# A change to a kernel

A Trainium2 kernel in raw Bass. Each change is traced through the code before it is run; then its result is given, and at the end why.

## The inputs

From the reference program:

~~~python
kernel_name = 'mk_vit_tower_cls_d1_tok_img1024_r4_01a92c'
~~~

The reference program's inputs, by name, type and shape:

~~~text
x: float32 [16, 96, 96, 3]
cls_tok: float32 [1, 1, 256]
L0_tok_W_proj: float32 [256, 768]
L0_tok_b_proj: float32 [256]
L0_tok_pos_emb: float32 [36, 256]
L0_attn_Wq: float32 [256, 256]
L0_attn_Wk: float32 [256, 256]
L0_attn_Wv: float32 [256, 256]
L0_attn_Wo: float32 [256, 256]
L0_attn_bo: float32 [256]
L0_attn_betas: float32 [1, 4, 1, 1]
L0_attn_mem: float32 [4, 64, 64]
L0_attn_z: float32 [4, 64, 1]
L0_ffn_ln_gamma: float32 [256]
L0_ffn_ln_beta: float32 [256]
L0_ffn_router_w: float32 [8, 256]
L0_ffn_w12: float32 [8, 2048, 256]
L0_ffn_w3: float32 [8, 256, 1024]
~~~

## The kernel

This version passes the check below. Parts that the changes do not touch are left out, as marked.

~~~python
from contextlib import ExitStack
import numpy as np
import concourse.bass as bass
from concourse import mybir
F32 = mybir.dt.float32
F32R = mybir.dt.float32r
BF16 = mybir.dt.bfloat16
U32 = mybir.dt.uint32
ALU = mybir.AluOpType
ACT = mybir.ActivationFunctionType
AX_X = mybir.AxisListType.X
P = 128
D = 256
KD = D // P
IMAGES, SIDE, PATCH, CHANNELS = 16, 96, 16, 3
NPATCH = (SIDE // PATCH) ** 2
S = NPATCH + 1
T = IMAGES * S
KE = PATCH * PATCH * CHANNELS // P
IMG_PER_GROUP = P // S
G_ROWS = IMG_PER_GROUP * S
GROUPS = -(-T // G_ROWS)
ROWS = [min(G_ROWS, T - g * G_ROWS) for g in range(GROUPS)]
HEADS, HD = 4, 64
HALF = T // 2
EXPERTS, TOPK = 8, 2
F = 1024
FC = F // P
CAP = -(-T * TOPK * 5 // (4 * EXPERTS))
CW = 192
TAIL = CW - P
PAIRS = EXPERTS // 2
EPS = 1e-5
W12_PARTS = 4
W12_PART = KD * 2 * F // W12_PARTS
FAR = 4096.0
MASKED = -3.0e38
def vit_tower(nc, xT, wpT, pos_cls, bias_rows, wqkvoT, bo, betas, mem_diag, z4, gamma, beta, routerT, w12T, w3T,
              c_mask, c_before, c_ident, c_slots, c_token, c_base, c_head, out):
    with ExitStack() as ctx:
        def sb(name, shape, dt=F32):
            return ctx.enter_context(nc.sbuf_tensor(name, shape, dt))
        def sem(name):
            return ctx.enter_context(nc.semaphore(name))
        bank = [ctx.enter_context(nc.psum_tensor(f"bank{i}", [P, 512], F32)) for i in range(8)]
# ... lines 46 to 70 left out
        def split_buffers(b):
            return [sb(f"{n}_{b}", [P, size], F32R) for n, size in
                    (("w12_hi", KD * 2 * F), ("w12_lo", KD * 2 * F), ("w3_hi", FC * D), ("w3_lo", FC * D))]
        w_split = [split_buffers(0)]
        dense = ExitStack()
        def sb1(name, shape, dt=F32):
            return dense.enter_context(nc.sbuf_tensor(name, shape, dt))
# ... lines 78 to 83 left out
        before = sb1("before", [G_ROWS, G_ROWS])
# ... lines 85 to 88 left out
        def in_x_space(rows, a, b, c):
            start = x_taken[0]
            x_taken[0] += a * b * c
            return x_flat[0:rows, start:start + a * b * c].rearrange("p (a b c) -> p a b c", a=a, b=b)
# ... lines 93 to 106 left out
        TP = GROUPS * G_ROWS
        WP, XG = KE * D, KE * G_ROWS
# ... lines 109 to 249 left out
        def cols(g):
            return slice(g * G_ROWS, g * G_ROWS + ROWS[g])
        WIDE = [(m, n) for n in range(2) for m in range(2)]
        QK = [(0, 0), (0, 1), (1, 0), (1, 1), (0, 2), (0, 3), (1, 2), (1, 3)]
        QK_BANK = (6, 7, 0, 1)
        def half(n):
            return slice(n * HALF, (n + 1) * HALF)
        S_BANK = ((0, 1), (2, 3))
        PT_BANK = 4
        PV_BANK, WO_BANK = 5, 6
        ROUTER_BANK = 7
        PLACE_BANK = 3
# ... lines 262 to 307 left out
        def _(pe):
            E_BANK, T_BANK, V_BANK = (0, 1), (2, 3), (4, 5)
            def embed(g):
                R = ROWS[g]
# ... lines 312 to 324 left out
            def turn_hn(g):
                R = ROWS[g]
                if g == 0:
                    pe.wait_ge(in_ident, 16)
                pe.wait_ge(hn_done, g + 1)
                if g >= 2:
                    pe.wait_ge(hnT_lo_done, g - 1)
                for k in range(KD):
                    tr = pe.transpose(bank[T_BANK[g % 2]][:, k * P:k * P + R], hn[0:R, g, k * P:(k + 1) * P], ident[0:R, 0:R])
                tr.then_inc(hnT_in_psum, 1)
# ... lines 335 to 368 left out
                if t < GROUPS:
                    embed(t)
                if t >= GROUPS:
                    query_key(2 * (t - GROUPS))
                    query_key(2 * (t - GROUPS) + 1)
                if 1 <= t <= GROUPS:
                    turn_hn(t - 1)
                if t >= 2:
                    value(t - 2)
            for u in range(4, 8):
                query_key(u)
            def memory_den():
                pe.wait_ge(v_done, GROUPS)
                for g in range(GROUPS):
                    R = ROWS[g]
                    for m in range(2):
                        if g == 0 or cols(g - 1).stop <= HALF < cols(g).stop:
                            pe.wait_ge(sq_done, (1 if g == 0 else 3) + m)
                        mm = pe.matmul(bank[4][0:R, g * HEADS:(g + 1) * HEADS], sqT[:, m, cols(g)], z_sb[:, m, :],
                                       start=(m == 0), stop=(m == 1))
                mm.then_inc(den_in_psum, 1)
            def memory_turn():
                pe.wait_ge(den_done, 1)
                for g in range(GROUPS):
                    R = ROWS[g]
                    b, c = g // (GROUPS // 2), g % (GROUPS // 2) * G_ROWS
                    tr = pe.transpose(bank[4 + b][0:2 * HEADS, c:c + R],
                                      den_split[0:R, g, :, :].bitcast(F32).rearrange("p s h -> p (s h)"), ident[0:R, 0:R])
                tr.then_inc(denT_in_psum, 1)
            def memory():
                pe.wait_ge(denT_done, 2)
                for n, (m, hf) in enumerate(WIDE):
                    if n == 0:
                        pe.wait_ge(k_done, 4)
                    if n >= 2:
                        pe.wait_ge(mem_done, n - 1)
                    pe.matmul(bank[4 + n % 2][:, 0:HALF], head_rows_r[:, m, :], denT[:, half(hf)], start=True, stop=True)
                    pe.matmul(bank[6 + n % 2][:, 0:HALF], mem_bd[:, m, :], sqT[:, m, half(hf)],
                              start=True, stop=True).then_inc(mem_in_psum, 1)
            def score(g):
                R = ROWS[g]
                if g >= 2:
                    pe.wait_ge(exp_done, g - 1)
                for hh in range(2):
                    pe.matmul(bank[S_BANK[g % 2][hh]][0:R, 0:2 * R].rearrange("p (h c) -> p h c", h=2), ident_bf[:, 0:R],
                              mask_bf[:, 0:R].unsqueeze(1).broadcast_to([G_ROWS, 2, R]), start=True, stop=False, skip_group_check=True)
                for hd in range(HEADS):
                    rows = slice(HD * (hd % 2), HD * (hd % 2) + HD)
                    mm = pe.matmul(bank[S_BANK[g % 2][hd % 2]][0:R, (hd // 2) * R:(hd // 2 + 1) * R], qT[rows, hd // 2, cols(g)],
                                   kT[rows, hd // 2, cols(g)], start=False, stop=True, skip_group_check=True)
                mm.then_inc(s_in_psum, 1)
            def turn_probs(g):
                R = ROWS[g]
                pe.wait_ge(pn_done, g + 1)
                if g == 0:
                    pe.wait_ge(mem_done, 4)
                if g >= 1:
                    pe.wait_ge(pT_done, g)
                for hd in range(HEADS):
                    tr = pe.transpose(bank[PT_BANK][0:R, hd * R:(hd + 1) * R], probs[0:R, g % 2, hd, 0:R], ident[0:R, 0:R])
                tr.then_inc(pT_in_psum, 1)
            def attend(g):
                R = ROWS[g]
                pe.wait_ge(pT_done, g + 1)
                if g >= 1:
                    pe.wait_ge(ao_done, g)
                for hd in range(HEADS):
                    rows = slice(HD * (hd % 2), HD * (hd % 2) + HD)
                    mm = pe.matmul(bank[PV_BANK][rows, (hd // 2) * R:(hd // 2 + 1) * R],
                                   v_sb[0:R, g, hd * HD:(hd + 1) * HD], probsT[0:R, g % 2, hd, 0:R], start=True, stop=True)
                mm.then_inc(pv_done, 1)
            def project(g):
                R = ROWS[g]
                pe.wait_ge(ao_done, g + 1)
                if g >= 1:
                    pe.wait_ge(h2_done, g)
                for k in range(2):
                    mm = pe.matmul(bank[WO_BANK][0:R, 0:D], aoT[:, g % 2, k, 0:R], w_sb[:, 3, k, :],
                                   start=(k == 0), stop=(k == 1))
                mm.then_inc(wo_done, 1)
            def turn_xn(g):
                R = ROWS[g]
                pe.wait_ge(xn_done, g + 1)
                if g >= 1:
                    pe.wait_ge(logits_read, g)
                for k in range(KD):
                    tr = pe.transpose(bank[ROUTER_BANK][:, k * P:k * P + R], xn[0:R, g, k * P:(k + 1) * P], ident[0:R, 0:R])
                tr.then_inc(xnT_in_psum, 1)
            def route(g):
                R = ROWS[g]
                pe.wait_ge(xnT_done, g + 1)
                for k in range(KD):
                    mm = pe.matmul(bank[ROUTER_BANK][0:R, 2 * P:2 * P + EXPERTS], xnT[:, g % 2, k, 0:R],
                                   router_sb[:, k, :], start=(k == 0), stop=(k == KD - 1))
                mm.then_inc(logits_in_psum, 1)
            pe.wait_ge(k_done, 4)
            pe.wait_ge(mask_set, 1)
            score(0)
            score(1)
            memory_den()
            score(2)
            memory_turn()
            memory()
            for t in range(GROUPS + 7):
                for lag, stage in ((6, route), (3, turn_probs), (4, project), (5, turn_xn), (0, score), (3, attend)):
                    if 0 <= t - lag < GROUPS and not (stage == score and t - lag < 3):
                        stage(t - lag)
            pe.wait_ge(hot_done, 1)
            for g in range(GROUPS - 1):
                later = GROUPS - 1 - g
                pe.matmul(bank[PLACE_BANK][0:G_ROWS, (g + 1) * EXPERTS:GROUPS * EXPERTS].rearrange("p (g e) -> p g e", e=EXPERTS),
                          ones[:, :], hot[:, g:g + 1, :].broadcast_to([G_ROWS, later, EXPERTS]),
                          start=(g == 0), stop=False, skip_group_check=True)
            pe.wait_ge(hot_done, 2)
            mm = pe.matmul(bank[PLACE_BANK][0:G_ROWS, 0:GROUPS * EXPERTS], before[:, :],
                           hot[:, :, :].rearrange("p g e -> p (g e)"), start=False, stop=True, skip_group_check=True)
            mm.then_inc(count_done, 1)
            def gather(i, b):
                pe.wait_ge(pick_done, 2 * (2 * i + b) + 1)
                for k in range(KD):
                    for part, x in enumerate((xn_hi, xn_lo)):
                        for g in range(GROUPS):
                            if k == 0 and part == 0 and g == GROUPS // 2:
                                pe.wait_ge(pick_done, 2 * (2 * i + b) + 2)
                            R = ROWS[g]
                            mm = pe.matmul(bank[4 + k][:, part * CW:(part + 1) * CW], x[0:R, g, k * P:(k + 1) * P],
                                           pick[0:R, g, :], start=(g == 0), stop=(g == GROUPS - 1))
                    mm.then_inc(gather_done, 1)
            def slot_info(i, b):
                for s in range(2):
                    o = bank[5][:, 2 * CW + 4 * s:2 * CW + 4 * s + 4]
                    for g in range(GROUPS):
                        R = ROWS[g]
                        mm = pe.matmul(o, pick[0:R, g, s * TAIL:s * TAIL + P],
                                       info[0:R, bass.ds(2 * i + b, 1), g, :].rearrange("p o c -> p (o c)"),
                                       start=(g == 0), stop=(g == GROUPS - 1))
                mm.then_inc(slots_in_psum, 1)
            def weights_ready(i, b):
                pe.wait_ge(w12_hi_done, W12_PARTS * (2 * i + b + 1))
                for n in range(2):
                    pe.wait_ge(w12_lo_done[n], W12_PARTS // 2 * (2 * i + b + 1))
            def gate_up(i, b, fc):
                hi, lo = (w.rearrange("p (k f) -> p k f", k=KD) for w in (w_split[b][0][:, :], w_split[b][1][:, :]))
                for part in range(2):
                    n = 2 * (fc % 2) + part
                    pe.wait_ge(summed[n], 4 * (2 * i + b) + fc // 2 + 1)
                    ws = slice(part * F + fc * P, part * F + (fc + 1) * P)
                    both, o = bank[n][:, 0:2 * CW], bank[n][:, 0:CW]
                    for k in range(KD):
                        tokens = xb[:, k, :, :].rearrange("p s c -> p (s c)")
                        if k < KD - 1:
                            pe.matmul(both, hi[:, k, ws], tokens, start=(k == 0), stop=False, skip_group_check=True)
                            pe.matmul(o, lo[:, k, ws], xb[:, k, 0, :], start=False, stop=False, skip_group_check=True)
                        else:
                            pe.matmul(o, lo[:, k, ws], xb[:, k, 0, :], start=False, stop=False, skip_group_check=True)
                            mm = pe.matmul(both, hi[:, k, ws], tokens, start=False, stop=True, skip_group_check=True)
                    mm.then_inc(gu_done, 1)
            def down(e, b, fc, tiles=(0, 1)):
                hi, lo = (w.rearrange("p (f d) -> p f d", f=FC) for w in (w_split[b][2][:, :], w_split[b][3][:, :]))
                if fc == 0:
                    pe.wait_ge(w3_hi_done, e + 1)
                    pe.wait_ge(w3_lo_done, e + 1)
                    for s in tiles:
                        pe.wait_ge(yw_done[s], e + 1)
                pe.wait_ge(hid_hi_done, FC * e + fc + 1)
                pe.wait_ge(hid_lo_done, 4 + FC * e + fc + 1)
                for s in tiles:
                    o = bank[6 + s][:, 0:D]
                    slots = slice(s * TAIL, s * TAIL + P)
                    pe.matmul(o, hid_hi[b][:, fc, slots], hi[:, fc, :], start=(fc == 0), stop=False)
                    pe.matmul(o, hid_hi[b][:, fc, slots], lo[:, fc, :], start=False, stop=False)
                    mm = pe.matmul(o, hid_lo[b][:, fc, slots], hi[:, fc, :], start=False, stop=(fc == FC - 1))
                    if fc == FC - 1:
                        mm.then_inc(y_done, 1)
            def expert(i, b, first=False, last=False):
                pe.wait_ge(xb_done, 2 * (2 * i + b) + 2)
                weights_ready(i, b)
                for fc in range(FC):
                    gate_up(i, b, fc)
                    if fc == 0:
                        slot_info(i, b)
                    if last and fc < FC // 2:
                        down(2 * i + b - 1, 1 - b, 2 * fc)
                        down(2 * i + b - 1, 1 - b, 2 * fc + 1)
                    elif not first and not last and fc % 2 == 1:
                        down(2 * i + b - 1, 1 - b, fc // 2)
                if not last:
                    pe.wait_ge(slots_taken, 2 * i + b + 1)
                    gather(i + b, 1 - b)
                if not first and not last:
                    for fc in range(FC // 2, FC):
                        down(2 * i + b - 1, 1 - b, fc)
            pe.wait_ge(xn_hi_done, GROUPS)
            pe.wait_ge(xn_lo_done, GROUPS)
            gather(0, 0)
            pe.wait_ge(info_done, 1)
            expert(0, 0, first=True)
            with pe.Fori(0, PAIRS - 1) as i:
                expert(i, 1)
                expert(i + 1, 0)
            expert(PAIRS - 1, 1, last=True)
            for s in range(2):
# ... lines 571 to 573 left out
        def _(act):
# ... lines 575 to 577 left out
            def copy_hnT(g):
                R = ROWS[g]
                act.wait_ge(hnT_in_psum, g + 1)
                if g == 0:
                    act.wait_ge(hnT_pad, 1)
                act.activation(hnT_hi[:, :, cols(g)], bank[2 + g % 2][:, 0:2 * P].rearrange("p (k c) -> p k c", k=KD)[:, :, 0:R],
                               ACT.Copy).then_inc(hnT_done, 1)
            def copy_v(g):
                R = ROWS[g]
                act.wait_ge(v_in_psum, g + 1)
                act.activation(v_sb[0:R, g, :], bank[4 + g % 2][0:R, 0:D], ACT.Copy).then_inc(v_done, 1)
            def split_x(g):
                act.wait_ge(in_x[g], 16)
                if g >= 2:
                    act.wait_ge(embed_done, g - 1)
                act.activation(x_hi[g % 2], x_sb[:, g, :, :], ACT.Copy).then_inc(x_hi_done, 1)
            act.wait_ge(in_embed, 16)
            for n in range(2):
                ks = slice(n * KE // 2, (n + 1) * KE // 2)
                act.activation(wp_hi[:, ks, :], wp_sb[:, ks, :], ACT.Copy).then_inc(wp_hi_done, 1)
            split_x(0)
            act.wait_ge(in_w, 16)
            for which in (2, 0, 1):
                act.activation(w_hi[:, which, :, :], w_sb[:, which, :, :], ACT.Copy).then_inc(w_hi_done, 1)
                if which == 2:
                    split_x(1)
            def take_qk(u):
                which, n = QK[u]
                m, hf = WIDE[n]
                to, done = ((qT, q_done), (kT, k_done))[which]
                act.wait_ge(qk_in_psum, u + 1)
                act.activation(to[:, m, half(hf)], bank[QK_BANK[u % 4]][:, 0:HALF], ACT.Copy).then_inc(done, 1)
            def exp_q(n):
                m, hf = WIDE[n]
                act.wait_ge(qneg_done, n + 1)
                act.activation(qneg[:, m, half(hf)], qneg[:, m, half(hf)], ACT.Exp).then_inc(qexp_done, 1)
            for t in range(GROUPS + 2):
                if t + 2 < GROUPS:
                    split_x(t + 2)
                if 1 <= t <= GROUPS:
                    copy_hnT(t - 1)
                if t >= 2:
                    copy_v(t - 2)
                if t >= GROUPS:
                    take_qk(2 * (t - GROUPS))
                    take_qk(2 * (t - GROUPS) + 1)
            act.wait_ge(in_attn, 96)
            act.activation(gate[:, :], gate[:, :], ACT.Exp, scale=-1.0).then_inc(gate_exp, 1)
            exp_q(0)
            exp_q(1)
            take_qk(4)
            take_qk(5)
            take_qk(6)
            take_qk(7)
            exp_q(2)
            exp_q(3)
            def split_w12(i, b, parts):
                for n in parts:
                    if n == 0:
                        act.wait_ge(w12_in[b], 16 * i + 16)
                    piece = slice(n * W12_PART, (n + 1) * W12_PART)
                    act.activation(w_split[b][0][:, piece], w12[b][:, piece], ACT.Copy).then_inc(w12_hi_done, 1)
            def softmax(t):
                R = ROWS[t]
                act.wait_ge(max_done, t + 1)
                if t >= 2:
                    act.wait_ge(pT_in_psum, t - 1)
                for hd in range(HEADS):
                    a = act.activation(probs[0:R, t % 2, hd, 0:R], bank[S_BANK[t % 2][hd % 2]][0:R, (hd // 2) * R:(hd // 2 + 1) * R], ACT.Exp,
                                       bias=negmax[0:R, t, hd:hd + 1], accum_out=psums[0:R, t, hd:hd + 1])
                a.then_inc(exp_done, 1)
            def copy_probsT(g):
                R = ROWS[g]
                act.wait_ge(pT_in_psum, g + 1)
                if g >= 2:
                    act.wait_ge(pv_done, g - 1)
                act.activation(probsT[0:R, g % 2, :, 0:R], bank[PT_BANK][0:R, 0:HEADS * R].rearrange("p (h c) -> p h c", h=HEADS),
                               ACT.Copy).then_inc(pT_done, 1)
            def split_xn(g):
                R = ROWS[g]
                act.wait_ge(xn_done, g + 1)
                act.activation(xn_hi[0:R, g, :], xn[0:R, g, :], ACT.Copy).then_inc(xn_hi_done, 1)
            def copy_xnT(g):
                R = ROWS[g]
                act.wait_ge(xnT_in_psum, g + 1)
                if g >= 2:
                    act.wait_ge(logits_in_psum, g - 1)
                act.activation(xnT[:, g % 2, :, 0:R], bank[ROUTER_BANK][:, 0:2 * P].rearrange("p (k c) -> p k c", k=KD)[:, :, 0:R],
                               ACT.Copy).then_inc(xnT_done, 1)
            softmax(0)
            softmax(1)
            act.wait_ge(denT_in_psum, 1)
            first = GROUPS // 2 * G_ROWS
            act.activation(denT[:, 0:first], bank[4][0:2 * HEADS, 0:first], ACT.Copy).then_inc(denT_done, 1)
            act.activation(denT[:, first:T], bank[5][0:2 * HEADS, 0:T - first], ACT.Copy).then_inc(denT_done, 1)
            for n in range(len(WIDE)):
                act.wait_ge(mem_in_psum, n + 1)
                if n >= 2:
                    act.wait_ge(mem_done, n - 1)
                act.activation(memgate[:, n % 2, :], bank[4 + n % 2][:, 0:HALF], ACT.Copy).then_inc(memgate_done, 1)
            for t in range(GROUPS + 7):
                for lag, stage in ((6, split_xn), (1, softmax), (5, copy_xnT), (2, copy_probsT)):
                    if 0 <= t - lag < GROUPS and not (stage == softmax and t - lag < 2):
                        stage(t - lag)
                if t < W12_PARTS:
                    split_w12(0, 0, (t,))
            act.wait_ge(gap_done, 1)
            act.activation(e1[:, :], gap[:, :], ACT.Exp).then_inc(e1_done, 1)
            W12_STEPS = (0, 2, 4, 6)
            def take_tokens(i, b):
                for k in range(KD):
                    act.wait_ge(gather_done, 2 * (2 * i + b) + k + 1)
                    act.activation(xb[:, k, :, :], bank[4 + k][:, 0:2 * CW].rearrange("p (b c) -> p b c", b=2),
                                   ACT.Copy).then_inc(xb_done, 1)
            def outputs(i, b):
                act.wait_ge(slots_done, 2 * i + b + 1)
                for s in range(2):
                    act.wait_ge(y_done, 2 * (2 * i + b) + s + 1)
                    act.wait_ge(yw_free[2 * b + s], i + 1)
                    act.activation(yw[2 * b + s], bank[6 + s][:, 0:D], ACT.Copy,
                                   scale=w_slot[b][:, s:s + 1]).then_inc(yw_done[s], 1)
            def expert(i, b, first=False, last=False):
                for fc in range(FC + 3):
                    if fc < FC:
                        for part in range(2):
                            n = 2 * (fc % 2) + part
                            act.wait_ge(gu_done, 2 * FC * (2 * i + b) + 2 * fc + part + 1)
                            act.wait_ge(summed[2 * ((fc - 1) % 2) + part], 4 * (2 * i + b) + (fc - 1) // 2 + 2)
                            act.activation(hi_lo[:, part, :], bank[n][:, CW:2 * CW], ACT.Copy).then_inc(hi_lo_out, 1)
                    if fc >= 3:
                        n = fc - 3
                        act.wait_ge(hid_done, FC * (2 * i + b) + n + 1)
                        act.activation(hid_hi[b][:, n, :], hid[:, n % 4, :], ACT.Copy).then_inc(hid_hi_done, 1)
                    if 1 <= fc <= FC:
                        n = fc - 1
                        act.wait_ge(summed[2 * (n % 2)], 4 * (2 * i + b) + n // 2 + 2)
                        act.activation(sg[:, n % 2, :], gate_sum[:, n % 2, :], ACT.Silu).then_inc(silu_done, 1)
                    if not last and fc in W12_STEPS:
                        split_w12(i + b, 1 - b, (W12_STEPS.index(fc),))
                    if not last and fc == FC:
                        take_tokens(i + b, 1 - b)
                    if last and fc == 4:
                        outputs(i + b - 1, 1 - b)
                if not first and not last:
                    outputs(i + b - 1, 1 - b)
            act.activation(unused[:, :], gap[:, :], ACT.Silu)
            act.wait_ge(h2_stored, 16 * GROUPS)
            take_tokens(0, 0)
            expert(0, 0, first=True)
            with act.Fori(0, PAIRS - 1) as i:
                expert(i, 1)
                expert(i + 1, 0)
            expert(PAIRS - 1, 1, last=True)
            outputs(PAIRS - 1, 1)
        @block.vector
        def _(dve):
            steps = [0]
            def then(ins):
                steps[0] += 1
                ins.then_inc(dve_step, 1)
                dve.wait_ge(dve_step, steps[0])
            dve.memset(minus_half[:, :], -0.5).then_inc(consts_set, 1)
            dve.memset(ones[:, :], 1.0)
            dve.wait_ge(in_ident, 16)
            dve.tensor_copy(ident_bf[:, :], ident[0:G_ROWS, 0:G_ROWS])
            dve.memset(logits[:, :, :], 0.0)
            dve.memset(top[:, :, :], 0.0)
            dve.memset(top_i[:, :, :], 0)
            dve.memset(den[:, :, :], 1.0)
            dve.memset(hot[:, :, :], 0.0)
            then(dve.memset(info[:, :, :, :].bitcast(F32), 0.0))
            def norm1(g):
                R = ROWS[g]
                dve.wait_ge(rstd1_done, g + 1)
                dve.tensor_scalar(hn[0:R, g, :], h[0:R, g, :], mv1[0:R, g, 0:1], rstd1[0:R, g:g + 1],
                                  ALU.subtract, ALU.mult).then_inc(hn_done, 1)
            def split_x(g):
                dve.wait_ge(x_hi_done, g + 1)
                dve.tensor_tensor(x_lo[g % 2], x_sb[:, g, :, :], x_hi[g % 2].bitcast(F32), ALU.subtract).then_inc(x_lo_done, 1)
            def split_hnT(g):
                R = ROWS[g]
                dve.wait_ge(hnT_done, g + 1)
                dve.tensor_tensor(hnT_lo[:, :, cols(g)], bank[2 + g % 2][:, 0:2 * P].rearrange("p (k c) -> p k c", k=KD)[:, :, 0:R],
                                  hnT_hi[:, :, cols(g)].bitcast(F32), ALU.subtract).then_inc(hnT_lo_done, 1)
            dve.memset(hnT_lo[:, :, T:TP].bitcast(F32), 0.0)
            dve.memset(hnT_hi[:, :, T:TP].bitcast(F32), 0.0).then_inc(hnT_pad, 1)
            dve.wait_ge(wp_hi_done, 1)
            dve.tensor_tensor(wp_lo[:, 0:KE // 2, :], wp_sb[:, 0:KE // 2, :], wp_hi[:, 0:KE // 2, :].bitcast(F32),
                              ALU.subtract).then_inc(wp_lo_done[0], 1)
            split_x(0)
            split_x(1)
            for g in range(GROUPS):
                R = ROWS[g]
                dve.wait_ge(embed_done, g + 1)
                if g == 0:
                    dve.wait_ge(pos_done, 1)
                dve.tensor_tensor(h[0:R, g, :], bank[g % 2][0:R, 0:D], pos[0:R, :], ALU.add).then_inc(h_copied, 1)
                dve.wait_ge(h_copied, g + 1)
                then(dve.bn_stats(stats[0:R, g, :], h[0:R, g, :]))
                then(dve.bn_aggr(mv1[0:R, g, :], stats[0:R, g, :]))
                dve.tensor_scalar(var1[0:R, g:g + 1], mv1[0:R, g, 1:2], EPS, None, ALU.add).then_inc(var1_done, 1)
                if g + 2 < GROUPS:
# ... lines 780 to 798 left out
                    dve.wait_ge(qexp_done, n + 1)
                    dve.scalar_tensor_tensor(out=sqT[:, m, half(hf)], in0=qT[:, m, half(hf)], scalar=0.0,
                                             in1=qneg[:, m, half(hf)], op0=ALU.max, op1=ALU.add).then_inc(sq_done, 1)
            def row_max(g):
                R = ROWS[g]
                dve.wait_ge(s_in_psum, g + 1)
                for hh in range(2):
                    max_ins = dve.tensor_reduce(negmax[0:R, g, hh::2], bank[S_BANK[g % 2][hh]][0:R, 0:2 * R].rearrange("p (h c) -> p h c", h=2),
                                                AX_X, ALU.max)
                then(max_ins)
                dve.tensor_scalar(negmax[0:R, g, :], negmax[0:R, g, :], -1.0, None, ALU.mult).then_inc(max_done, 1)
            def memory_den():
                dve.wait_ge(den_in_psum, 1)
                full = (GROUPS - 1) * HEADS
                den2 = den[:, :, :].rearrange("p g h -> p (g h)")
                dve.tensor_scalar(den2[:, 0:full], bank[4][0:G_ROWS, 0:full], 1e-6, None, ALU.add)
                then(dve.tensor_scalar(den2[0:ROWS[-1], full:full + HEADS], bank[4][0:ROWS[-1], full:full + HEADS], 1e-6, None, ALU.add))
                then(dve.reciprocal(den2, den2))
                then(dve.tensor_tensor(den[:, :, :], den[:, :, :], gate[:, :].unsqueeze(1).broadcast_to([G_ROWS, GROUPS, HEADS]), ALU.mult))
                then(dve.tensor_copy(den_split[:, :, 0, :], den[:, :, :]))
                dve.tensor_tensor(den_split[:, :, 1, :], den[:, :, :], den_split[:, :, 0, :].bitcast(F32),
                                  ALU.subtract).then_inc(den_done, 1)
            def memory_part(n, m, hf):
                dve.wait_ge(memgate_done, n + 1)
                dve.tensor_tensor(memT[:, m, half(hf)], bank[6 + n % 2][:, 0:HALF], memgate[:, n % 2, :], ALU.mult).then_inc(mem_done, 1)
            def normalise(g):
                R = ROWS[g]
                dve.wait_ge(exp_done, g + 1)
                then(dve.reciprocal(psums[0:R, g, :], psums[0:R, g, :]))
                then(dve.tensor_tensor(psums[0:R, g, :], psums[0:R, g, :], keep[0:R, :], ALU.mult))
                dve.tensor_tensor(probs[0:R, g % 2, :, 0:R], probs[0:R, g % 2, :, 0:R],
                                  psums[0:R, g, :].unsqueeze(2).broadcast_to([R, HEADS, R]), ALU.mult).then_inc(pn_done, 1)
            def add_memory(g):
                R = ROWS[g]
                dve.wait_ge(pv_done, g + 1)
                if g == 0:
                    dve.wait_ge(mem_done, 4)
                if g >= 2:
                    dve.wait_ge(wo_done, g - 1)
                dve.tensor_tensor(aoT[:, g % 2, :, 0:R], bank[PV_BANK][:, 0:2 * R].rearrange("p (m c) -> p m c", m=2),
                                  memT[:, :, cols(g)], ALU.add).then_inc(ao_done, 1)
            def residual(g):
                R = ROWS[g]
                dve.wait_ge(wo_done, g + 1)
                dve.wait_ge(h_bo_done, g + 1)
                dve.tensor_tensor(h2[0:R, g, :], bank[WO_BANK][0:R, 0:D], h[0:R, g, :], ALU.add).then_inc(h2_done, 1)
                dve.wait_ge(h2_done, g + 1)
                then(dve.bn_stats(stats[0:R, g, :], h2[0:R, g, :]))
                then(dve.bn_aggr(mv2[0:R, g, :], stats[0:R, g, :]))
                dve.tensor_scalar(var2[0:R, g:g + 1], mv2[0:R, g, 1:2], 1.0 + EPS, EPS * EPS, ALU.mult, ALU.add).then_inc(var2_done, 1)
            def norm2(g):
                R = ROWS[g]
                if g == 0:
                    dve.wait_ge(in_ffn, 128)
                then(dve.scalar_tensor_tensor(out=xg[0:R, g, :], in0=h2[0:R, g, :], scalar=mv2[0:R, g, 0:1],
                                              in1=gamma_b[0:R, :], op0=ALU.subtract, op1=ALU.mult))
                dve.wait_ge(rstd2_done, g + 1)
                dve.scalar_tensor_tensor(out=xn[0:R, g, :], in0=xg[0:R, g, :], scalar=rstd2[0:R, g:g + 1],
                                         in1=beta_b[0:R, :], op0=ALU.mult, op1=ALU.add).then_inc(xn_done, 1)
            def rank(g):
                R = ROWS[g]
                dve.wait_ge(logits_in_psum, g + 1)
                dve.tensor_scalar(logits[0:R, g, :], bank[ROUTER_BANK][0:R, 2 * P:2 * P + EXPERTS], 1e4, -1e4,
                                  ALU.min, ALU.max).then_inc(logits_read, 1)
                dve.wait_ge(logits_read, g + 1)
                then(dve.max(top[0:R, g, :], logits[0:R, g, :]))
                then(dve.max_index(top_i[0:R, g, :], top[0:R, g, :], logits[0:R, g, :]))
            def choices(g0, g1):
                R, gs = ROWS[g0], slice(g0, g1)
                then(dve.tensor_copy(top_f[:, gs, :], top_i[:, gs, :]))
                hots = expert_iota[:, :].unsqueeze(1).broadcast_to([G_ROWS, g1 - g0, EXPERTS])
                dve.tensor_tensor(hot0[:, gs, :], hots, top_f[:, gs, 0:1].broadcast_to([G_ROWS, g1 - g0, EXPERTS]), ALU.is_equal)
                then(dve.tensor_tensor(hot1[:, gs, :], hots, top_f[:, gs, 1:2].broadcast_to([G_ROWS, g1 - g0, EXPERTS]), ALU.is_equal))
                dve.tensor_tensor(hot[0:R, gs, :], hot0[0:R, gs, :], hot1[0:R, gs, :], ALU.add).then_inc(hot_done, 1)
            def split_w12(i, b):
                for n in range(W12_PARTS // 2, W12_PARTS):
                    dve.wait_ge(w12_hi_done, W12_PARTS * (2 * i + b) + n + 1)
                    piece = slice(n * W12_PART, (n + 1) * W12_PART)
                    yield dve.tensor_tensor(w_split[b][1][:, piece], w12[b][:, piece], w_split[b][0][:, piece].bitcast(F32),
                                            ALU.subtract).then_inc(w12_lo_done[0], 1)
            def split_w3(i, b):
                dve.wait_ge(w3_in[b], 16 * i + 16)
                dve.tensor_copy(w_split[b][2][:, :], w3[b][:, :]).then_inc(w3_hi_done, 1)
            def choose(i, b, halves=(0, 1)):
                for part in halves:
                    gs = (slice(0, GROUPS // 2), slice(GROUPS // 2, GROUPS))[part]
                    n = gs.stop - gs.start
                    dve.tensor_tensor(pick[:, gs, :], slot_iota[:, :].unsqueeze(1).broadcast_to([G_ROWS, n, CW]),
                                      place[:, bass.ds(2 * i + b, 1), gs].rearrange("p o g -> p (o g)").unsqueeze(2).broadcast_to([G_ROWS, n, CW]),
                                      ALU.is_equal).then_inc(pick_done, 1)
            row_max(0)
            row_max(1)
            memory_den()
            normalise(0)
            normalise(1)
            row_max(2)
            split_w3(0, 0)
            for n, (m, hf) in enumerate(WIDE):
                memory_part(n, m, hf)
            for t in range(GROUPS + 7):
                for lag, stage in ((5, residual), (4, add_memory), (1, row_max), (6, rank), (5, norm2), (2, normalise)):
                    if 0 <= t - lag < GROUPS and not (stage == row_max and t - lag < 3 or stage == normalise and t - lag < 2):
                        stage(t - lag)
                if t == GROUPS + 4:
                    choices(0, GROUPS - 1)
            choices(GROUPS - 1, GROUPS)
            dve.wait_ge(count_done, 1)
            place_gp = place[:, :, :].rearrange("p e g -> p g e")
            then(dve.scalar_tensor_tensor(out=place_gp, in0=bank[PLACE_BANK][0:G_ROWS, 0:GROUPS * EXPERTS].rearrange("p (g e) -> p g e", e=EXPERTS),
                                          scalar=1.0, in1=hot[:, :, :], op0=ALU.add, op1=ALU.mult))
            dve.tensor_scalar(place[:, :, :], place[:, :, :], -1.0, None, ALU.add).then_inc(place_done, 1)
            dve.wait_ge(place_done, 1)
            dve.wait_ge(xn_lo_done, GROUPS)
            choose(0, 0)
            dve.tensor_tensor(gap[:, :], top[:, :, 1], top[:, :, 0], ALU.subtract).then_inc(gap_done, 1)
            dve.wait_ge(e1_done, 1)
            then(dve.tensor_scalar(p0[:, :], e1[:, :], 1.0, 1e-12, ALU.add, ALU.add))
            then(dve.reciprocal(p0[:, :], p0[:, :]))
            then(dve.tensor_tensor(p1[:, :], p0[:, :], e1[:, :], ALU.mult))
            wt_gp = wt[:, :, :].rearrange("p e g -> p g e")
            wt1_gp = wt1[:, :, :].rearrange("p e g -> p g e")
            dve.tensor_tensor(wt_gp, hot0[:, :, :], p0[:, :].unsqueeze(2).broadcast_to([G_ROWS, GROUPS, EXPERTS]), ALU.mult)
            then(dve.tensor_tensor(wt1_gp, hot1[:, :, :], p1[:, :].unsqueeze(2).broadcast_to([G_ROWS, GROUPS, EXPERTS]), ALU.mult))
            then(dve.tensor_tensor(wt[:, :, :], wt[:, :, :], wt1[:, :, :], ALU.add))
            dve.tensor_copy(info[:, :, :, 0], token_info[:, :].unsqueeze(1).broadcast_to([G_ROWS, EXPERTS, GROUPS]))
            then(dve.tensor_copy(info[:, :, :, 1], wt[:, :, :]))
            dve.tensor_tensor(info[:, :, :, 2], wt[:, :, :], info[:, :, :, 1].bitcast(F32), ALU.subtract).then_inc(info_done, 1)
            def take_slots(i, b):
                dve.wait_ge(slots_in_psum, 2 * i + b + 1)
                dve.tensor_copy(slot_raw[b][:, :, :], bank[5][:, 2 * CW:2 * CW + 8].rearrange("p (n c) -> p n c", c=4)).then_inc(slots_taken, 1)
            def slots(i, b):
                dve.wait_ge(yw_free[2 * b + 1], i + 1)
                dve.wait_ge(slots_taken, 2 * i + b + 1)
                dve.tensor_tensor(w_slot[b][:, :], slot_raw[b][:, :, 1], slot_raw[b][:, :, 2], ALU.add)
                dve.tensor_tensor(slot_token[b][:, :], slot_raw[b][:, :, 0], slot_base[:, :], ALU.add).then_inc(slots_done, 1)
            def expert(i, b, first=False, last=False):
                pieces = None if last else split_w12(i + b, 1 - b)
                for fc in range(FC + 4):
                    if 2 <= fc <= FC + 1:
                        n = fc - 2
                        dve.wait_ge(hid_lo_done, FC * (2 * i + b) + n + 1)
                        dve.wait_ge(silu_done, FC * (2 * i + b) + n + 1)
                        dve.wait_ge(summed[2 * (n % 2) + 1], 4 * (2 * i + b) + n // 2 + 2)
                        dve.tensor_tensor(hid[:, n % 4, :], sg[:, n % 2, :], up_sum[:, n % 4, :], ALU.mult).then_inc(hid_done, 1)
                    if fc >= 4:
                        n = fc - 4
                        dve.wait_ge(hid_hi_done, FC * (2 * i + b) + n + 1)
                        dve.tensor_tensor(hid_lo[b][:, n, :], hid[:, n % 4, :], hid_hi[b][:, n, :].bitcast(F32),
                                          ALU.subtract).then_inc(hid_lo_done, 1)
                    if fc < FC:
                        for part, total in enumerate((gate_sum[:, fc % 2, :], up_sum[:, fc % 4, :])):
                            n = 2 * (fc % 2) + part
                            dve.wait_ge(hi_lo_out, 2 * FC * (2 * i + b) + 2 * fc + part + 1)
                            dve.tensor_tensor(total, bank[n][:, 0:CW], hi_lo[:, part, :], ALU.add).then_inc(summed[n], 1)
                    if fc == 1:
                        if not first:
                            dve.wait_ge(yw_done[1], 2 * i + b)
                            split_w3(i, b)
                    if fc == 1:
                        take_slots(i, b)
                    if fc == (3 if last else 4) and not first:
                        slots(i + b - 1, 1 - b)
                    if not last:
                        if fc in (2, 3):
                            choose(i + b, 1 - b, (fc - 2,))
                        if fc in ((5, 7) if first else (FC, FC + 2)):
                            next(pieces)
            expert(0, 0, first=True)
            with dve.Fori(0, PAIRS - 1) as i:
                expert(i, 1)
                expert(i + 1, 0)
            expert(PAIRS - 1, 1, last=True)
            slots(PAIRS - 1, 1)
        @block.gpsimd
        def _(pool):
            pool.wait_ge(wp_hi_done, 2)
            pool.tensor_tensor(wp_lo[:, KE // 2:KE, :], wp_sb[:, KE // 2:KE, :], wp_hi[:, KE // 2:KE, :].bitcast(F32),
                               ALU.subtract).then_inc(wp_lo_done[1], 1)
            pool.wait_ge(in_pos, 32)
            pool.tensor_tensor(pos[:, :], pos[:, :], bias[:, :], ALU.add).then_inc(pos_done, 1)
            pool.wait_ge(consts_set, 1)
            for g in range(GROUPS):
                R = ROWS[g]
                if g < 3:
                    pool.wait_ge(w_hi_done, g + 1)
                    which = (2, 0, 1)[g]
                    pool.tensor_tensor(w_lo[:, which, :, :], w_sb[:, which, :, :], w_hi[:, which, :, :].bitcast(F32),
                                       ALU.subtract).then_inc(w_lo_done, 1)
                pool.wait_ge(var1_done, g + 1)
                pool.tensor_tensor(rstd1[0:R, g:g + 1], var1[0:R, g:g + 1], minus_half[0:R, :], ALU.pow).then_inc(rstd1_done, 1)
            pool.wait_ge(in_attn, 96)
            for g in range(GROUPS):
                R = ROWS[g]
                pool.wait_ge(hn_done, g + 1)
                pool.tensor_tensor(h[0:R, g, :], h[0:R, g, :], bo_b[0:R, :], ALU.add).then_inc(h_bo_done, 1)
            def split_w12(e, n, done=w12_lo_done[1]):
                pool.wait_ge(w12_hi_done, W12_PARTS * e + n + 1)
                piece = slice(n * W12_PART, (n + 1) * W12_PART)
                pool.tensor_tensor(w_split[e % 2][1][:, piece], w12[e % 2][:, piece], w_split[e % 2][0][:, piece].bitcast(F32),
                                   ALU.subtract).then_inc(done, 1)
            def split_w3(e):
                pool.wait_ge(w3_hi_done, e + 1)
                pool.tensor_tensor(w_split[e % 2][3][:, :], w3[e % 2][:, :], w_split[e % 2][2][:, :].bitcast(F32),
                                   ALU.subtract).then_inc(w3_lo_done, 1)
            def split_xn(g):
                R = ROWS[g]
                pool.wait_ge(xn_hi_done, g + 1)
                pool.tensor_tensor(xn_lo[0:R, g, :], xn[0:R, g, :], xn_hi[0:R, g, :].bitcast(F32), ALU.subtract).then_inc(xn_lo_done, 1)
            for n in range(W12_PARTS):
                split_w12(0, n, w12_lo_done[n < W12_PARTS // 2])
            for t in range(GROUPS + 1):
                if t < GROUPS:
                    R = ROWS[t]
                    pool.wait_ge(var2_done, t + 1)
                    pool.tensor_tensor(rstd2[0:R, t:t + 1], var2[0:R, t:t + 1], minus_half[0:R, :], ALU.pow).then_inc(rstd2_done, 1)
                if t >= 1:
                    split_xn(t - 1)
            def scatter(e, s):
                n = 2 * (e % 2) + s
                pool.wait_ge(yw_done[s], e + 2)
                pool.indirect_dma_start(out=out, out_offset=bass.IndirectOffsetOnAxis(ap=slot_token[e % 2][:, s:s + 1], axis=0),
                                        in_=yw[n], in_offset=None, bounds_check=T - 1, oob_is_err=False,
                                        compute_op=ALU.add).then_inc(scattered[n], 16)
            def scatter_end(e, s):
                n = 2 * (e % 2) + s
                pool.wait_ge(scattered[n], 16 * (e // 2) + 16)
                pool.sem_inc(yw_free[n], 1)
# ... lines 1026 to 1043 left out
    before = (q[:, None] < q[None, :]).astype(np.float32)
# ... lines 1045 to 1053 left out
def kernel(x, cls_tok, L0_tok_W_proj, L0_tok_b_proj, L0_tok_pos_emb, L0_attn_Wq, L0_attn_Wk, L0_attn_Wv, L0_attn_Wo,
# ... lines 1055 to 1059 left out
    def to_partitions(a, k):
        return a.reshape(k, P, -1).transpose(1, 0, 2)
# ... lines 1062 to 1075 left out
    arrays = [
        tokens.transpose(0, 3, 2, 1),
        to_partitions(np.asarray(L0_tok_W_proj).T, KE),
        np.tile(image_rows, (IMG_PER_GROUP, 1)),
        np.tile(bias_rows, (IMG_PER_GROUP, 1)),
# ... lines 1081 to 1089 left out
    for n, a in enumerate(arrays):
        a = np.ascontiguousarray(a)
        inputs[f"in{n}"] = a
        args.append(nc.dram_tensor(f"in{n}", a.shape, mybir.dt.from_np(a.dtype), kind="ExternalInput").ap())
    args.append(nc.dram_tensor("out", (T, D), F32, kind="ExternalOutput").ap())
# ... lines 1095 to 1098 left out
~~~

## The check

Each version is built for the chip and then run in the instruction-level simulator with its race detector on. The run must end, and the outputs must be finite and agree with the reference within bounds. A version can fail by a data race, a semaphore race, a deadlock, NaN or inf, wrong values, a read of memory that it has not written, or a refusal by the build. The simulator fills memory that was never written with NaN and refuses most reads of bytes that still belong to an earlier tile. The race detector takes semaphore waits and drains, with what follows from them, as order. Queue order serves between TensorE's matmuls and transposes, except in the row-tile case below; on another engine it does not order a compute instruction's write after an earlier compute instruction's read, whatever the distance. It also counts as data races, when nothing orders them, two engines on one PSUM bank and 32-partition quadrant, reads included; two matmuls from different row tiles of one tiling mode into one bank and quadrant; and two Pool instructions in which different Q7 cores both read or both write the same 16 partitions, the cores being counted from each operand's start partition. A wait on an engine's compute instruction covers its earlier compute instructions. Most reads of SBUF or PSUM bytes last written under another tensor's name are refused, padding included.

## Change 1, to the kernel above

~~~diff
--- before.py
+++ after.py
@@ -466,8 +466,8 @@
             score(0)
             score(1)
             memory_den()
+            memory_turn()
             score(2)
-            memory_turn()
             memory()
             for t in range(GROUPS + 7):
                 for lag, stage in ((6, route), (3, turn_probs), (4, project), (5, turn_xn), (0, score), (3, attend)):
@@ -676,7 +676,7 @@
                     act.wait_ge(mem_done, n - 1)
                 act.activation(memgate[:, n % 2, :], bank[4 + n % 2][:, 0:HALF], ACT.Copy).then_inc(memgate_done, 1)
             for t in range(GROUPS + 7):
-                for lag, stage in ((6, split_xn), (1, softmax), (5, copy_xnT), (2, copy_probsT)):
+                for lag, stage in ((1, softmax), (2, copy_probsT), (6, split_xn), (5, copy_xnT)):
                     if 0 <= t - lag < GROUPS and not (stage == softmax and t - lag < 2):
                         stage(t - lag)
                 if t < W12_PARTS:
~~~

### Trace

1. The diff, hunk by hunk.
   - Hunk 1 (TensorE): `memory_turn()` moves ahead of `score(2)`. It touches banks 4 and 5, `den_split`, `den_done` and `denT_in_psum`. `score(2)` touches banks 0 and 1, `exp_done` and `s_in_psum`.
   - Hunk 2 (ScalarE): the stage tuple in the 13-trip loop changes from split_xn, softmax, copy_xnT, copy_probsT to softmax, copy_probsT, split_xn, copy_xnT. It touches `probs`, `psums`, `probsT`, `xn_hi`, `xnT`, banks 0 to 4 and 7, and `exp_done`, `pT_done`, `xn_hi_done`, `xnT_done`.

2. Sizes. S = 37, T = 592, G_ROWS = 111, GROUPS = 6, and the last group has 37 rows. The loops over `GROUPS + 7` run t = 0..12.

3. Hunk 1: can `memory_turn` block now that it comes before `score(2)`? It waits `den_done` 1. VectorE reaches that through `row_max(0)`, `row_max(1)`, `memory_den`, which need `s_in_psum` 1 and 2 and `den_in_psum` 1. All three come from TensorE instructions issued earlier (score 0, score 1, memory_den). `normalise` and `row_max(2)` come after `den_done` on VectorE. No cycle arises.

4. Hunk 1: are banks 4 and 5 free when the transposes write? VectorE's reads of bank 4 precede `den_done` on its queue, and a wait covers earlier instructions. The value copies from banks 4 and 5 are covered by `pe.wait_ge(v_done, GROUPS)` in `memory_den`. `score(2)` uses `S_BANK[0]` = (0, 1) and still waits `exp_done` 1, which follows `max_done` 1 and so the reads of `row_max(0)`. ScalarE issues `softmax(0)` and `softmax(1)` before its `denT_in_psum` wait, so `exp_done` 1 arrives. `memory()` still waits `denT_done` 2. The Trainium skill's PSUM page forbids two engines on one bank and quadrant at once; these waits keep them apart.

5. Hunk 2, early trips. At t = 2 ScalarE runs `copy_probsT(0)`, which waits `pT_in_psum` 1 from `turn_probs(0)` in TensorE trip 3. ScalarE thus waits for a TensorE trip one ahead of its own. At t = 3 it runs `softmax(2)`, `copy_probsT(1)`, the latter served by TensorE trip 4. At t = 4 it runs `softmax(3)`, `copy_probsT(2)`, served by TensorE trip 5. TensorE's order within a trip is route (lag 6), turn_probs (3), project (4), turn_xn (5), score (0), attend (3). Through trip 5, `t - 6` is negative, so no route stands in front of turn_probs.

6. Trip t = 5, with real numbers. ScalarE: `softmax(4)` waits `max_done` 5. VectorE trip 5 starts with `residual(0)`, which needs `wo_done` 1 from `project(0)` in TensorE trip 4; this is reachable, as is `row_max(4)` after `score(4)` in trip 4. Next on ScalarE comes `copy_probsT(3)`: `act.wait_ge(pT_in_psum, g + 1)` with g = 3, so 4. `split_xn(-1)` is skipped. `copy_xnT(0)` comes after it.

7. Who supplies `pT_in_psum` 4? Only `turn_probs` increments it, once per group, so `turn_probs(3)` must run. It lies in TensorE trip 6 (lag 3). The first stage of trip 6 is `route(0)`, whose line is `pe.wait_ge(xnT_done, g + 1)`, so `xnT_done` 1.

8. Who supplies `xnT_done` 1? Only `copy_xnT`, and `copy_xnT(0)` sits on ScalarE in trip 5, now behind `copy_probsT(3)`. ScalarE waits on `turn_probs(3)`, which sits behind `route(0)`, which waits on `copy_xnT(0)`, which sits behind ScalarE's own wait. Each engine's waits stand in its own instruction stream, so neither can be passed. The cycle closes.

9. Did the old order have it? At t = 5 it ran `copy_xnT(0)` before `copy_probsT(3)`. That copy needs `xnT_in_psum` 1 from `turn_xn(0)` in TensorE trip 5, ahead of `route(0)`. So `xnT_done` 1 arrived, `route(0)` passed and `turn_probs(3)` ran. The reordering alone creates the cycle.

10. Remaining place: `split_xn` later in the trip. It reads `xn` and writes `xn_hi` after `xn_done`; its own wait is unchanged, and its first call is at t = 6, which is never reached. No new unordered access shows in the trips before the stall: `copy_probsT` keeps its `pv_done` wait and `softmax` its `pT_in_psum` wait.

11. Weighing. Hunk 1 is ordered by `den_done`, `v_done` and `exp_done`. Hunk 2 gives a circular wait between ScalarE trip 5 and TensorE trip 6 that does not depend on timing. The forecast is a hang, met before any output is complete.

Verdict before the run: it deadlocks (chance of passing: 2 in 100).

### Result

The version deadlocked.

~~~text
DeadlockException: Deadlock detected!
simulate(): machine quiescent with 27 timeline(s) still parked — deadlock:
  core 0 I-1738: parked on SemWait { wait: SyncWait { sync_type: semaphore, id: 153, ant_name: Some("pT_in_psum"), wait_mode: sem_ge_imm, wait_value: Some(4), wait_reg: None }, receive_overhead_ns: 4 }
  core 0 I-2573: parked on SemWait { wait: SyncWait { sync_type: semaphore, id: 167, ant_name: Some("logits_in_psum"), wait_mode: sem_ge_imm, wait_value: Some(1), wait_reg: None }, receive_overhead_ns: 7 }
  core 0 I-3331: parked on SemWait { wait: SyncWait { sync_type: semaphore, id: 163, ant_name: Some("xn_hi_done"), wait_mode: sem_ge_imm, wait_value: Some(1), wait_reg: None }, receive_overhead_ns: 35 }
[cut]
~~~

## Trying a fix

Steps 7 and 8 found this fault. `pT_in_psum` at 4 is ScalarE's wait in `copy_probsT(3)`; `logits_in_psum` at 1 is `rank(0)`, behind `route(0)`; `xn_hi_done` at 1 is Pool's `split_xn(0)`. The rest is cut. `copy_xnT` must precede `copy_probsT`; only that pair need swap back.

~~~diff
--- before.py
+++ after.py
@@ -677,5 +677,5 @@
                 act.activation(memgate[:, n % 2, :], bank[4 + n % 2][:, 0:HALF], ACT.Copy).then_inc(memgate_done, 1)
             for t in range(GROUPS + 7):
-                for lag, stage in ((1, softmax), (2, copy_probsT), (6, split_xn), (5, copy_xnT)):
+                for lag, stage in ((1, softmax), (5, copy_xnT), (2, copy_probsT), (6, split_xn)):
                     if 0 <= t - lag < GROUPS and not (stage == softmax and t - lag < 2):
                         stage(t - lag)
~~~

In trip 5 `copy_xnT(0)` now signals `route(0)`, so `turn_probs(3)` can serve `copy_probsT(3)`. The new risk is the late `split_xn`: `norm2(g)` needs Pool's `rstd2` of g, behind `split_xn(g - 2)`, which ScalarE issues in trip g + 4, one before `norm2(g)`. Nothing ahead of it there needs `norm2(g)`, so no cycle shows. Counts and buffers are unchanged; left-out aliases are a small risk. Chance of passing: 94 in 100.

The patched version passed the check.

The run confirms that `copy_xnT` ahead of `copy_probsT` cures the circular wait; it was not run on a chip. The patch gives up one part of the change, `copy_probsT` ahead of `copy_xnT`, and keeps `softmax` first and `split_xn` behind `copy_probsT`. It also puts `copy_xnT` ahead of `split_xn`, which neither the kernel nor the change did. No run tested the first hunk alone. Another place, untried, is TensorE's tuple, with `turn_probs` ahead of `route`.

## Why change 1 failed

The deciding rule is in the code: each wait stands in its engine's own stream, and no later stage can pass it. Before the change, `copy_xnT` stood ahead of `copy_probsT` in every trip that ran both. A chip would hang too: the Trainium skill's page on debugging hangs names an unsatisfiable set of semaphore waits as a cause, and its PSUM page says that ScalarE's queue is strict FIFO.

The trace in hindsight. The forecast of the trace was right, and steps 6 to 8 decided it.

The recount holds: 592 tokens in groups of 111 give 6 groups with a last one of 37, and 13 trips. Lag 2 puts `copy_probsT(3)` in trip 5, and lag 3 puts `turn_probs(3)` in trip 6.

The patched version keeps `memory_turn()` before `score(2)`, so what steps 3 and 4 conclude of the first hunk stands under this check. The cycle is traced on printed lines; the "only" of steps 7 and 8 takes the left-out lines to hold no other increment of `pT_in_psum` or `xnT_done`.

To carry over. When stages of a software-pipelined loop are reordered on one engine, take each wait that another engine serves, and list what that engine must pass first; if one of those waits is served, directly or through further engines, only by a stage now placed behind the first wait, the loop deadlocks.
